# A change to a kernel

A Trainium2 kernel in raw Bass. Each change is traced through the code before it is run; then its result is given, and at the end why.

## The inputs

The reference program's inputs, by name, type and shape:

~~~text
x: float32 [16, 256, 256]
ctx_1024: float32 [16, 256, 256]
L0_attn_w_qkv: float32 [256, 768]
L0_attn_w_o: float32 [256, 256]
L0_xattn_Wq: float32 [256, 256]
L0_xattn_bq: float32 [256]
L0_xattn_Wk: float32 [256, 256]
L0_xattn_bk: float32 [256]
L0_xattn_Wv: float32 [256, 256]
L0_xattn_bv: float32 [256]
L0_xattn_Wo: float32 [256, 256]
L0_xattn_bo: float32 [256]
L0_ffn_w_gate: int32 [768, 256]
L0_ffn_w_up: int32 [768, 256]
L0_ffn_w_down: int32 [256, 768]
~~~

## The kernel

This version passes the check below. Parts that the changes do not touch are left out, as marked.

~~~python
from contextlib import ExitStack
import concourse.bass as bass
from concourse import mybir
P = 128
SEQS, SEQ, D = 16, 256, 256
HEADS, HD = 16, 16
HIDDEN = 768
GROUP = 2
TOK = GROUP * SEQ
TT = TOK // P
GROUPS = SEQS // GROUP
DK = D // P
HK = HIDDEN // P
PAIRS = HEADS // 2
SLOT = P // 2
MAX_ROW = 3 * HD
VW = 32
SELECT_AT = {("q", "hi"): HD, ("k", "hi"): 0, ("q", "lo"): 4 * P + HD, ("k", "lo"): 4 * P + 3 * HD}
SELECTS = 8 * P + 3 * HD
EPS = 1e-5
MASKED = -1e30
QSCALE = 1.0 / 127.0
SELF_SCALE = 1.0 / 16.0
CROSS_SCALE = 1.0 / 4.0
WEIGHTS = ["sq", "sk", "sv", "so", "cq", "ck", "cv", "co"]
BANKS = 3
PROBS = 6
SCORE_LEAD = 22
WEIGH_LAG = 2
MAXIMA_AT = 2
NORMALISE_AT, TURN_AT, OUTPUT_AT, NORM_AT = 1, 4, 6, 9
STAGES = {"c0": 0, "c1": 1, "s0": 2, "s1": 3}
def stacks_of(what, first=0, last=PAIRS):
    return [("stack", what, t) for t in range(first, last)]
X_SIDE = ([("transpose", "x", 0), ("transpose", "x", 1), ("project", "sq", 0), ("project", "sq", 1), ("value", "sv", 0)]
          + stacks_of("sq") + [("project", "sk", 0), ("project", "sk", 1), ("value", "sv", 1)] + stacks_of("sk"))
CTX_SIDE = [("transpose", "ctx", 0), ("transpose", "ctx", 1)]
CTX_KEYS = [("project", "ck", 0), ("project", "ck", 1)]
CTX_TAIL = [("value", "cv", 0), ("value", "cv", 1)] + stacks_of("ck", 0, 6)
X1_SIDE = ([("transpose", "x1", 0), ("transpose", "x1", 1)] + stacks_of("ck", 6) + [("project", "cq", 0), ("project", "cq", 1)]
           + stacks_of("cq", 0, 1))
BOTH_SIDES = (stacks_of("cq", 1, 3) + [("transpose", "x", 0)] + stacks_of("cq", 3, 4) + [("transpose", "x", 1)]
              + stacks_of("cq", 4, 5) + [("project", "sq", 0)] + stacks_of("cq", 5, 7) + [("value", "sv", 0)]
              + stacks_of("cq", 7, 8) + [("project", "sq", 1)]
              + stacks_of("sq") + [("project", "sk", 0), ("project", "sk", 1), ("value", "sv", 1)] + stacks_of("sk"))
FFN = [("transpose", "x2", 0), ("transpose", "x2", 1)]
for _k in range(HK):
    FFN += [("gate", "", _k), ("up", "", _k)] + ([("split", "", _k - 1)] if _k else [])
FFN += [("split", "", HK - 1)]
DOWN = [("down", "", 0), ("down", "", 1)]
NORM_Y = [("norm", "y0", 0), ("norm", "y1", 0)]
FREE = ("split", "norm", "gather")
def attention_steps(stages, early, late, tail):
    steps, total, late_from = [], HEADS * len(stages), None
    early, late, tail = list(early), list(late), list(tail)
    if "c1" not in stages:
        late_from = HEADS + SCORE_LEAD
    elif "s0" not in stages:
        tail, late = tail + late, []
    end = total + SCORE_LEAD + WEIGH_LAG
    for n in range(end + NORM_AT):
        if n < total:
            steps.append(("scores", stages[n // HEADS], n % HEADS))
        if n < total and n % HEADS == HEADS - 1 and stages[n // HEADS][0] == "s":
            steps.append(("gather", stages[n // HEADS], 0))
        j = (n - HEADS - MAXIMA_AT) // HEADS
        if n >= HEADS + MAXIMA_AT and (n - HEADS - MAXIMA_AT) % HEADS == 0 and j < len(stages):
            steps.append(("maxima", stages[j], 0))
        m = n - SCORE_LEAD
        if 0 <= m < total:
            steps.append(("exps", stages[m // HEADS], m % HEADS))
        w = m - WEIGH_LAG
        if 0 <= w < total and w % 4 == 3:
            steps.append(("weigh", stages[w // HEADS], w % HEADS // 4))
        j, after = (w - (HEADS - 1)) // HEADS, (w - (HEADS - 1)) % HEADS
        if w >= HEADS - 1 and j < len(stages):
            st = stages[j]
            if after == NORMALISE_AT:
                steps += [("normalise", st, 0), ("normalise", st, 1)]
            if after == TURN_AT:
                steps.append(("turn", st, 0))
            if after == OUTPUT_AT:
                steps.append(("output", st, 0))
            if after == NORM_AT:
                steps.append(("norm", st, 0))
                if st == "c1":
                    late_from = n + 1
        if early:
            steps.append(early.pop(0))
        elif late_from is not None and n >= late_from:
            if not late and n >= end and st == "s1":
                late, tail = tail, []
            if late:
                steps.append(late.pop(0))
                while late and late[0][0] in FREE:
                    steps.append(late.pop(0))
    return steps + late + tail
def drained_by(step):
    kind, what, n = step
    if kind == "stack":
        return "act" if what != "sk" or n % 2 == 0 else "dve"
    return "act" if (kind, what) == ("value", "sv") else "dve"
def signals(step):
    kind, what, n = step
    out = {}
    if kind not in FREE + ("scores", "exps", "weigh"):
        out["made"] = 1
        out["drained_" + drained_by(step)] = 1
    if kind in ("transpose", "project", "turn", "gate"):
        out["high"] = 1
    if kind == "scores":
        out["scores"] = out["row_max"] = 1
    if kind == "maxima":
        out["max_sent"] = 32
    if kind == "gather":
        out["neg_max"] = 2
    if kind == "exps":
        out["logits"] = out["exps"] = 1
        out["masked"] = 1 if what[0] == "s" else 0
    if kind == "weigh":
        out["summed"] = out["unweighed"] = 1
    if kind == "normalise":
        out["dve_own"] = 1
    if kind in ("output", "down"):
        out["dve_own"], out["stats"], out["pool_own"], out["rstd"] = 1, 2, 1, 1
    if kind == "norm":
        out[{"s": "x1", "c": "x2", "y": "y"}[what[0]]] = 2
    if kind == "split":
        out["hidden_high"] = out["hidden"] = 1
    if (kind, what[:1]) == ("norm", "y"):
        out["stored"] = 16
    if (kind, n) == ("transpose", 0) and what in ("x", "x1"):
        out["residual_" + what] = 1
    if (kind, n) == ("transpose", 0) and what in ("x", "ctx"):
        out["loaded_" + what] = 16
    return out
PROLOGUE = X_SIDE + attention_steps(["s0", "s1"], [], CTX_SIDE + CTX_KEYS, CTX_TAIL)
BODY = X1_SIDE + attention_steps(["c0", "c1", "s0", "s1"], BOTH_SIDES, FFN + CTX_SIDE + DOWN + CTX_KEYS + NORM_Y, CTX_TAIL)
EPILOGUE = X1_SIDE + attention_steps(["c0", "c1"], stacks_of("cq", 1), FFN + DOWN + NORM_Y, [])
NAMES = sorted({name for table in (BODY, EPILOGUE) for step in table for name in signals(step)})
class Tally:
    def __init__(self):
        self.start = {name: 0 for name in NAMES}
        self.local = dict(self.start)
        self.marks = {}
    def enter(self, turn):
        self.marks = {}
        for name in NAMES:
            total = {t: sum(signals(s).get(name, 0) for s in t_steps) for t, t_steps in (("p", PROLOGUE), ("b", BODY))}
            self.start[name] = turn * total["b"] + total["p"]
            self.local[name] = 0
    def now(self, name):
        return self.start[name] + self.local[name]
    def passed(self, step):
        for name, n in signals(step).items():
            self.local[name] += n
            self.marks[step, name] = self.now(name)
    def after(self, step, name):
        return self.marks.get((step, name), self.start[name])
    def slot(self, name):
        return self.local[name] % 2
    def bank(self):
        return self.local["made"] % BANKS
def wait_for(eng, sem, value):
    if not (isinstance(value, int) and value <= 0):
        eng.wait_ge(sem, value)
def decoder_layer(nc, x, ctx_in, weights, w_gate_up, w_down, bias_qk, bias_vo, selectors, ident_in, mask_in, out):
    f32, f32r, bf16, i32 = mybir.dt.float32, mybir.dt.float32r, mybir.dt.bfloat16, mybir.dt.int32
    ALU, ACT, AX = mybir.AluOpType, mybir.ActivationFunctionType, mybir.AxisListType.X
    stack = ExitStack()
    with stack:
        def sb(name, shape, dt=f32):
            return stack.enter_context(nc.sbuf_tensor(name, shape, dt))
# ... lines 174 to 187 left out
        x1 = sb("x1", [P, TT, D])
# ... lines 189 to 191 left out
        p_hi = sb("p_hi", [P, DK, TOK], f32r)
        p_lo = sb("p_lo", [P, DK, TOK], f32r)
        stacks = {w: sb("stack_" + w, [P, PAIRS, TOK], f32r) for w in ("sq", "sk", "cq", "ck")}
        h_hi, h_lo = stacks["cq"], stacks["ck"]
# ... lines 196 to 207 left out
        hidden = sb("hidden", [P, 2, TOK])
# ... lines 209 to 212 left out
        general = stack.enter_context(nc.psum_tensor("general", [P, BANKS, 512], f32))
        score = stack.enter_context(nc.psum_tensor("score", [P, 2, 512], f32))
        logit = stack.enter_context(nc.psum_tensor("logit", [P, 2, 512], f32))
        summed = stack.enter_context(nc.psum_tensor("summed", [P, 2, SEQ], f32))
        sem = {name: stack.enter_context(nc.semaphore(name)) for name in NAMES}
        consts_in = stack.enter_context(nc.semaphore("consts_in"))
        staged = [stack.enter_context(nc.semaphore(f"staged{n}")) for n in range(6)]
        unstaged = stack.enter_context(nc.semaphore("unstaged"))
        prepared = stack.enter_context(nc.semaphore("prepared"))
        waited = stack.enter_context(nc.semaphore("waited"))
        lot_hi = stack.enter_context(nc.semaphore("lot_hi"))
        block = stack.enter_context(nc.Block())
        def group_rows(dram, g):
            return dram.rearrange("(g t p) d -> g p t d", t=TT, p=P)[g]
        def feature_bias(what, j):
            return {"cq": b_qk[:, j:j + 1], "ck": b_qk[:, 2 + j:3 + j]}.get(what, 0.0)
        def head_index(h):
            return (h % 2) * PAIRS + h // 2
        def apart(eng):
            eng.sem_inc(waited, 1)
        def tables(eng, tally, walk):
            walk(PROLOGUE, 0, None)
            with eng.Fori(0, GROUPS - 1) as i:
                tally.enter(i)
                walk(BODY, i + 1, i)
            tally.enter(GROUPS - 1)
            walk(EPILOGUE, None, GROUPS - 1)
        stage = [values["sv"][:].rearrange("p a b c -> p (a b c)"), values["cv"][:].rearrange("p a b c -> p (a b c)")]
        LOTS = [(weights[:, 0:2048], 2048, f32), (weights[:, 2048:4096], 2048, f32), (w_gate_up[:, 0:1536], 1536, i32),
                (w_gate_up[:, 1536:3072], 1536, i32), (w_down, 1536, i32), (selectors, SELECTS, f32)]
        @block.sync
        def _(sp):
            for dst, src in ((ident, ident_in), (probs[:, 0, 0:P], mask_in), (b_qk, bias_qk), (b_vo, bias_vo)):
                sp.dma_start(dst[:], src).then_inc(consts_in, 16)
            for n, (src, cols, dt) in enumerate(LOTS):
                if n >= 2:
                    sp.wait_ge(unstaged, n - 1)
                sp.dma_start(stage[n % 2][:, 0:cols].bitcast(dt), src).then_inc(staged[n], 16)
            tally = Tally()
            sp.sem_inc(sem["stored"], 1)
            sp.dma_start(x_in[:], group_rows(x, 0)).then_inc(sem["loaded_x"], 16)
            sp.dma_start(ctx[:], group_rows(ctx_in, 0)).then_inc(sem["loaded_ctx"], 16)
            def walk(steps, front, back):
                for step in steps:
                    kind, what, n = step
                    if (kind, what, n) == ("transpose", "x", 1):
                        sp.wait_ge(sem["made"], tally.now("made") + 1)
                        apart(sp)
                        sp.wait_ge(sem["residual_x"], tally.now("residual_x"))
                        apart(sp)
                        sp.dma_start(x_in[:], group_rows(x, (front + 1) % GROUPS)).then_inc(sem["loaded_x"], 16)
                    if (kind, what, n) == ("transpose", "ctx", 1):
                        sp.wait_ge(sem["made"], tally.now("made") + 1)
                        apart(sp)
                        sp.dma_start(ctx[:], group_rows(ctx_in, (front + 1) % GROUPS)).then_inc(sem["loaded_ctx"], 16)
                    if kind == "maxima":
                        b = int(what[1])
                        q = stacks[what[0] + "q"]
                        sp.wait_ge(sem["drained_dve"], tally.now("drained_dve") + 1)
                        for s in range(2):
                            row = s * SLOT + MAX_ROW
                            sp.dma_start(q[row:row + 1, :, b * SEQ:(b + 1) * SEQ].bitcast(f32),
                                         max_t[s * PAIRS:(s + 1) * PAIRS, :].bitcast(f32)).then_inc(sem["max_sent"], 16)
                    if (kind, what[:1]) == ("norm", "y"):
                        t = 2 * int(what[1])
                        sp.wait_ge(sem["y"], tally.now("y") + 2)
                        apart(sp)
                        sp.dma_start(group_rows(out, back)[:, t:t + 2, :], r2[:, t:t + 2, :]).then_inc(sem["stored"], 16)
                    tally.passed(step)
            tables(sp, tally, walk)
            sp.wait_ge(sem["loaded_x"], tally.now("loaded_x") + 16)
            sp.wait_ge(sem["loaded_ctx"], tally.now("loaded_ctx") + 16)
            sp.wait_ge(sem["stored"], tally.now("stored") + 1)
        @block.tensor
        def _(pe):
            pe.wait_ge(consts_in, 64)
            pe.wait_ge(prepared, 1)
            tally = Tally()
            def split_matmuls(dst, lhs, rhs):
                terms = [(l, r, k) for k in range(DK) for l, r in ((lhs[0], rhs[0]), (lhs[1], rhs[0]), (lhs[0], rhs[1]))]
                for n, (l, r, k) in enumerate(terms):
                    last = nc.tensor.matmul(dst, l(k), r(k), start=(n == 0), stop=(n == len(terms) - 1))
                return last
            def walk(steps, front, back):
                drains = []
                for step in steps:
                    kind, what, n = step
                    if "made" in signals(step):
                        bank = general[:, tally.bank(), :]
                        if len(drains) >= BANKS:
                            pe.wait_ge(sem[drains[-BANKS][0]], drains[-BANKS][1])
                        elif steps is not PROLOGUE:
                            pe.wait_ge(sem["drained_dve"], tally.start["drained_dve"])
                            pe.wait_ge(sem["drained_act"], tally.start["drained_act"])
                        by = "drained_" + drained_by(step)
                        drains.append((by, tally.now(by) + 1))
                    if kind == "transpose":
                        src = {"x": x_in, "x1": x1, "ctx": ctx, "x2": r2}[what]
                        if what in ("x", "ctx"):
                            name = "loaded_" + what
                            pe.wait_ge(sem[name], tally.now(name) + (16 if n == 0 else 0))
                        else:
                            pe.wait_ge(sem[what], tally.now(what))
                        for tt in range(TT):
                            last = nc.tensor.transpose(bank[:, tt * P:(tt + 1) * P], src[:, tt, n * P:(n + 1) * P], ident[:])
                        last.then_inc(sem["made"], 1)
                    if kind in ("project", "value"):
                        src = {"sq": "x", "sk": "x", "sv": "x", "cq": "x1", "ck": "ctx", "cv": "ctx"}[what]
                        pe.wait_ge(sem["drained_dve"], tally.after(("transpose", src, 1), "drained_dve"))
                        w = WEIGHTS.index(what)
                        if kind == "project":
# ... lines 324 to 327 left out
                        else:
                            for m in range(2):
                                tok = slice((2 * n + m) * P, (2 * n + m + 1) * P)
                                last = split_matmuls(bank[:, m * D:(m + 1) * D],
                                                     [lambda k, t_=t_: t_[:, k, tok] for t_ in (t_hi, t_lo)],
                                                     [lambda k, w_=w_: w_[:, w, k, :] for w_ in (w_hi, w_lo)])
                        last.then_inc(sem["made"], 1)
                    if kind == "stack":
                        j = n // 4
                        pe.wait_ge(sem["drained_dve"], tally.after(("project", what, j), "drained_dve"))
                        high, low = (SELECT_AT[what[1], part] + P * (n % 4) for part in ("hi", "lo"))
                        nc.tensor.matmul(bank, select[:, high:high + P], p_hi[:, j, :], start=True, stop=False)
                        nc.tensor.matmul(bank, select[:, low:low + P], p_lo[:, j, :],
                                         start=False, stop=True).then_inc(sem["made"], 1)
                    if kind == "scores":
                        b, rows, t = int(what[1]), slice((n % 2) * SLOT, (n % 2 + 1) * SLOT), n // 2
                        q, k = stacks[what[0] + "q"], stacks[what[0] + "k"]
                        base = b * SEQ
                        if n < 2 * PAIRS:
                            for w in ("q", "k"):
                                made = ("stack", what[0] + w, t)
                                by = "drained_" + drained_by(made)
                                pe.wait_ge(sem[by], tally.after(made, by))
                        wait_for(pe, sem["row_max"], tally.now("row_max") - 1)
                        bank = score[:, tally.slot("scores"), :]
                        if what[0] == "c":
# ... lines 354 to 356 left out
                        else:
# ... lines 358 to 362 left out
                            last = nc.tensor.matmul(diagonal, ident_bf[:], causal[:].unsqueeze(1).broadcast_to([P, 2, P]),
                                                    start=False, stop=True, skip_group_check=True)
                        last.then_inc(sem["scores"], 1)
                    if kind == "maxima":
                        if what[0] == "s":
                            pe.wait_ge(sem["neg_max"], tally.after(("gather", what, 0), "neg_max"))
                        else:
                            pe.wait_ge(sem["row_max"], tally.after(("scores", what, HEADS - 1), "row_max"))
                        for qt in range(2):
                            last = nc.tensor.transpose(bank[0:HEADS, qt * P:(qt + 1) * P], neg_max[:, STAGES[what] % 2, qt, :], ident[:])
                        last.then_inc(sem["made"], 1)
                    if kind == "exps":
                        b, rows, t = int(what[1]), slice((n % 2) * SLOT, (n % 2 + 1) * SLOT), n // 2
                        q, k = stacks[what[0] + "q"], stacks[what[0] + "k"]
                        base = b * SEQ
                        if n == 0:
                            pe.wait_ge(sem["max_sent"], tally.after(("maxima", what, 0), "max_sent"))
                        wait_for(pe, sem["exps"], tally.now("exps") - 1)
                        bank = logit[:, tally.slot("logits"), :]
                        nc.tensor.matmul(bank[:, 0:SEQ], k[rows, t, base:base + P], q[rows, t, base:base + SEQ], start=True, stop=True)
# ... lines 383 to 389 left out
                    if kind == "weigh":
                        b, v = int(what[1]), values[what[0] + "v"]
                        if n == 0:
                            for part in range(2):
                                made = ("value", what[0] + "v", part)
                                by = "drained_" + drained_by(made)
                                pe.wait_ge(sem[by], tally.after(made, by))
                        ready = "masked" if what[0] == "s" else "exps"
                        pe.wait_ge(sem[ready], tally.after(("exps", what, 4 * n + 3), ready))
                        wait_for(pe, sem["unweighed"], tally.now("unweighed") - 1)
                        for kt in range(2):
                            first_q = P if (kt == 1 and what[0] == "s") else 0
# ... lines 402 to 408 left out
                    if kind == "normalise":
                        pe.wait_ge(sem["unweighed"], tally.after(("weigh", what, 3), "unweighed"))
                        for g in range(4):
                            last = nc.tensor.transpose(bank[:, g * P:(g + 1) * P], o_un[:, g, n * P:(n + 1) * P], ident[:])
                        last.then_inc(sem["made"], 1)
                    if kind == "turn":
                        pe.wait_ge(sem["drained_dve"], tally.after(("normalise", what, 1), "drained_dve"))
                        for k in range(DK):
                            for tt in range(2):
                                last = nc.tensor.transpose(bank[:, k * SEQ + tt * P:k * SEQ + (tt + 1) * P],
                                                           o_tok[:, tt, k * P:(k + 1) * P], ident[:])
                        last.then_inc(sem["made"], 1)
                    if kind == "output":
                        pe.wait_ge(sem["drained_dve"], tally.after(("turn", what, 0), "drained_dve"))
                        w = WEIGHTS.index(what[0] + "o")
                        for m in range(2):
# ... lines 425 to 428 left out
                        last.then_inc(sem["made"], 1)
                    if kind in ("gate", "up"):
                        pe.wait_ge(sem["drained_dve"], tally.after(("transpose", "x2", 1), "drained_dve"))
# ... lines 432 to 435 left out
                        last.then_inc(sem["made"], 1)
                    if kind == "down":
                        pe.wait_ge(sem["hidden"], tally.after(("split", "", HK - 1), "hidden"))
# ... lines 439 to 444 left out
                        last.then_inc(sem["made"], 1)
# ... lines 446 to 451 left out
        def _(act):
            act.wait_ge(consts_in, 64)
            act.wait_ge(prepared, 1)
            tally = Tally()
            def walk(steps, front, back):
                for step in steps:
                    kind, what, n = step
                    bank = general[:, tally.bank(), :]
                    if kind in ("transpose", "project", "turn"):
                        act.wait_ge(sem["made"], tally.now("made") + 1)
                        if kind == "turn":
                            nc.scalar.activation(o_hi[:].rearrange("p k t -> p (k t)"), bank, ACT.Identity).then_inc(sem["high"], 1)
                        elif kind == "transpose":
                            nc.scalar.activation(t_hi[:, n, :], bank, ACT.Identity).then_inc(sem["high"], 1)
                        else:
                            nc.scalar.activation(p_hi[:, n, :], bank, ACT.Identity,
                                                 bias=feature_bias(what, n)).then_inc(sem["high"], 1)
                    if kind == "stack" and drained_by(step) == "act":
                        act.wait_ge(sem["made"], tally.now("made") + 1)
                        nc.scalar.activation(stacks[what][:, n, :], bank, ACT.Identity,
                                             bias=b_qk[:, 4:5] if what[1] == "k" else 0.0).then_inc(sem["drained_act"], 1)
                    if (kind, what) == ("value", "sv"):
                        act.wait_ge(sem["made"], tally.now("made") + 1)
                        nc.scalar.copy(values["sv"][:, 2 * n:2 * n + 2, :, 0:HD],
                                       bank.rearrange("p (t h d) -> p t h d", t=2, h=HEADS)).then_inc(sem["drained_act"], 1)
                    if kind == "exps":
                        width = 2 * SEQ if what[0] == "c" else SEQ + P
                        act.wait_ge(sem["logits"], tally.now("logits") + 1)
                        nc.scalar.activation(probs[:, tally.local["exps"] % PROBS, 0:width], logit[:, tally.slot("logits"), 0:width], ACT.Exp,
                                             scale=CROSS_SCALE if what[0] == "c" else SELF_SCALE).then_inc(sem["exps"], 1)
                    if kind == "weigh":
                        act.wait_ge(sem["summed"], tally.now("summed") + 1)
                        nc.scalar.copy(o_un[:, n, :], summed[:, n % 2, :]).then_inc(sem["unweighed"], 1)
                    if kind == "gate":
                        act.wait_ge(sem["made"], tally.now("made") + 1)
                        nc.scalar.activation(tanh[:, n % 2, :], bank, ACT.Tanh, scale=0.5 * QSCALE).then_inc(sem["high"], 1)
                    if kind == "split":
                        act.wait_ge(sem["drained_dve"], tally.after(("up", "", n), "drained_dve"))
                        nc.scalar.copy(h_hi[:, n, :], hidden[:, n % 2, :]).then_inc(sem["hidden_high"], 1)
                    tally.passed(step)
            tables(act, tally, walk)
        @block.vector
        def _(dve):
            dve.wait_ge(consts_in, 64)
            nc.vector.tensor_copy(ident_bf[:], ident[:])
            nc.vector.tensor_copy(causal[:], probs[:, 0, 0:P])
# ... lines 498 to 500 left out
            for n, (_, cols, dt) in enumerate(LOTS):
                dve.wait_ge(staged[n], 16)
                src = stage[n % 2][:, 0:cols].bitcast(dt)
                if n < 2:
                    part = slice(n * cols, (n + 1) * cols)
                    nc.vector.tensor_copy(w_hi2[:, part], src).then_inc(lot_hi, 1)
                    dve.wait_ge(lot_hi, n + 1)
                    nc.vector.tensor_tensor(w_lo2[:, part], src, w_hi2[:, part].bitcast(f32), ALU.subtract).then_inc(unstaged, 1)
                else:
                    dst = [gate_up2[:, 0:1536], gate_up2[:, 1536:3072], down_w[:].rearrange("p k d -> p (k d)"),
                           select[:]][n - 2]
                    nc.vector.tensor_copy(dst, src).then_inc(unstaged, 1)
            dve.wait_ge(unstaged, len(LOTS))
            for n, w in enumerate(("sv", "cv")):
                nc.vector.memset(values[w][:, :, :, HD + 1:VW], 0.0)
# ... lines 516 to 518 left out
            def own(ins):
                own_done[0] += 1
                ins.then_inc(sem["dve_own"], 1)
                dve.wait_ge(sem["dve_own"], tally.now("dve_own") + own_done[0])
            own_done = [0]
            def normalise_stats(rows, which, first):
                for m in range(2):
                    last = nc.vector.bn_stats(bn[:, m, :], rows[:, first + m, :])
                    if m == 1:
                        own(last)
                        apart(dve)
                for m in range(2):
                    last = nc.vector.bn_aggr(norms[which][:, first + m, :], bn[:, m, :])
                    last.then_inc(sem["stats"], 1)
            def walk(steps, front, back):
                for step in steps:
# ... lines 535 to 538 left out
                    if mine and kind != "maxima":
                        dve.wait_ge(sem["made"], tally.now("made") + 1)
                    if kind in ("transpose", "project", "turn"):
                        dve.wait_ge(sem["high"], tally.now("high") + 1)
                        if kind == "turn":
                            nc.vector.tensor_tensor(o_lo[:].rearrange("p k t -> p (k t)"), bank,
                                                    o_hi[:].rearrange("p k t -> p (k t)").bitcast(f32), ALU.subtract).then_inc(sem["drained_dve"], 1)
                        elif kind == "transpose":
                            nc.vector.tensor_tensor(t_lo[:, n, :], bank, t_hi[:, n, :].bitcast(f32), ALU.subtract).then_inc(sem["drained_dve"], 1)
                        else:
                            nc.vector.scalar_tensor_tensor(out=p_lo[:, n, :], in0=bank, scalar=feature_bias(what, n),
                                                           in1=p_hi[:, n, :].bitcast(f32), op0=ALU.add,
                                                           op1=ALU.subtract).then_inc(sem["drained_dve"], 1)
                    if kind == "stack" and mine:
                        if what[1] == "k":
                            ins = nc.vector.tensor_scalar(stacks[what][:, n, :], bank, b_qk[:, 4:5], None, ALU.add)
                        else:
                            ins = nc.vector.tensor_copy(stacks[what][:, n, :], bank)
                        ins.then_inc(sem["drained_dve"], 1)
                    if (kind, what) == ("value", "cv"):
                        nc.vector.tensor_tensor(values["cv"][:, 2 * n:2 * n + 2, :, 0:HD],
                                                bank.rearrange("p (t h d) -> p t h d", t=2, h=HEADS),
                                                b_vo[:, 0, :].rearrange("p (h d) -> p h d", h=HEADS).unsqueeze(1).broadcast_to([P, 2, HEADS, HD]),
                                                ALU.add).then_inc(sem["drained_dve"], 1)
                    if kind == "scores":
                        dve.wait_ge(sem["scores"], tally.now("scores") + 1)
                        bank, at, par = score[:, tally.slot("scores"), :], head_index(n), STAGES[what] % 2
                        if what[0] == "c":
# ... lines 567 to 571 left out
                    if kind == "gather":
                        par = STAGES[what] % 2
                        dve.wait_ge(sem["row_max"], tally.after(("scores", what, HEADS - 1), "row_max"))
                        nc.vector.tensor_copy(neg_max[:, par, 0, :], row_max[:, par, 0, :]).then_inc(sem["neg_max"], 1)
                        nc.vector.tensor_tensor(neg_max[:, par, 1, :], row_max[:, par, 1, :], row_max[:, par, 2, :],
                                                ALU.min).then_inc(sem["neg_max"], 1)
                    if kind == "maxima":
                        dve.wait_ge(sem["made"], tally.now("made") + 1)
                        wait_for(dve, sem["max_sent"], tally.now("max_sent"))
                        nc.vector.tensor_copy(max_t[:], bank[0:HEADS, 0:SEQ]).then_inc(sem["drained_dve"], 1)
                    if kind == "normalise":
                        heads = bank.rearrange("p (h c) -> p h c", c=VW)
                        own(nc.vector.reciprocal(inv[:, n, :], heads[:, :, HD]))
                        nc.vector.tensor_tensor(o_tok[:, n, :].rearrange("p (h d) -> p h d", d=HD), heads[:, :, 0:HD],
                                                inv[:, n, :].unsqueeze(2).broadcast_to([P, HEADS, HD]), ALU.mult).then_inc(sem["drained_dve"], 1)
                    if kind == "output":
                        b, which = int(what[1]), "x1" if what[0] == "s" else "x2"
                        rows = r1 if what[0] == "s" else r2
                        res = "residual_x" if what[0] == "s" else "residual_x1"
                        dve.wait_ge(sem[res], tally.now(res))
                        ins = nc.vector.tensor_tensor(rows[:, 2 * b:2 * b + 2, :], bank.rearrange("p (t d) -> p t d", t=2),
                                                      rows[:, 2 * b:2 * b + 2, :], ALU.add)
                        ins.then_inc(sem["drained_dve"], 1)
                        dve.wait_ge(sem["drained_dve"], tally.now("drained_dve") + 1)
                        normalise_stats(rows, which, 2 * b)
                    if kind == "gate":
                        if n >= 1:
                            dve.wait_ge(sem["drained_dve"], tally.after(("up", "", n - 1), "drained_dve"))
                        dve.wait_ge(sem["high"], tally.now("high") + 1)
                        nc.vector.scalar_tensor_tensor(out=gated[:], in0=tanh[:, n % 2, :], scalar=1.0, in1=bank,
                                                       op0=ALU.add, op1=ALU.mult).then_inc(sem["drained_dve"], 1)
                    if kind == "up":
                        dve.wait_ge(sem["drained_dve"], tally.after(("gate", "", n), "drained_dve"))
                        if n >= 2:
                            dve.wait_ge(sem["hidden"], tally.after(("split", "", n - 2), "hidden"))
                        nc.vector.tensor_tensor(hidden[:, n % 2, :], gated[:], bank, ALU.mult).then_inc(sem["drained_dve"], 1)
                    if kind == "down":
                        rows = r2[:, 2 * n:2 * n + 2, :]
                        nc.vector.scalar_tensor_tensor(out=rows, in0=bank.rearrange("p (t d) -> p t d", t=2), scalar=0.5 * QSCALE ** 3,
                                                       in1=rows, op0=ALU.mult, op1=ALU.add).then_inc(sem["drained_dve"], 1)
                        dve.wait_ge(sem["drained_dve"], tally.now("drained_dve") + 1)
                        normalise_stats(r2, "y", 2 * n)
                    if kind == "norm":
                        dst, rows, which = {"s": (x1, r1, "x1"), "c": (r2, r2, "x2"), "y": (r2, r2, "y")}[what[0]]
                        made = ("down", "", int(what[1])) if what[0] == "y" else ("output", what, 0)
                        dve.wait_ge(sem["rstd"], tally.after(made, "rstd"))
                        for t in range(2 * int(what[1]), 2 * int(what[1]) + 2):
                            nc.vector.tensor_scalar(dst[:, t, :], rows[:, t, :], norms[which][:, t, 0:1], rstds[which][:, t:t + 1],
                                                    ALU.subtract, ALU.mult).then_inc(sem[which], 1)
                    tally.passed(step)
            tables(dve, tally, walk)
        @block.gpsimd
        def _(pool):
            pool.wait_ge(prepared, 1)
            tally = Tally()
            def own(ins):
                own_done[0] += 1
                ins.then_inc(sem["pool_own"], 1)
                pool.wait_ge(sem["pool_own"], tally.now("pool_own") + own_done[0])
                apart(pool)
            own_done = [0]
            def inverse_deviation(which, first):
                pool.wait_ge(sem["stats"], tally.now("stats") + 2)
                apart(pool)
                v, two = ve[which], slice(first, first + 2)
                own(nc.gpsimd.tensor_scalar(v[:, two], norms[which][:, two, 1], EPS, None, ALU.add))
                nc.gpsimd.tensor_tensor(rstds[which][:, two], v[:, two], half[:], ALU.pow).then_inc(sem["rstd"], 1)
            def walk(steps, front, back):
                for step in steps:
                    kind, what, n = step
                    own_done[0] = 0
                    if (kind, n) == ("transpose", 0) and what == "x":
                        pool.wait_ge(sem["loaded_x"], tally.now("loaded_x") + 16)
                        wait_for(pool, sem["x1"], tally.now("x1"))
                        apart(pool)
                        nc.gpsimd.tensor_copy(r1[:], x_in[:]).then_inc(sem["residual_x"], 1)
                    if (kind, n) == ("transpose", 0) and what == "x1":
                        pool.wait_ge(sem["x1"], tally.now("x1"))
                        pool.wait_ge(sem["stored"], tally.now("stored") + 1)
                        apart(pool)
                        nc.gpsimd.tensor_tensor(r2[:], x1[:], b_vo[:, 1, :].unsqueeze(1).broadcast_to([P, TT, D]),
                                                ALU.add).then_inc(sem["residual_x1"], 1)
                    if kind == "exps" and what[0] == "s":
                        pool.wait_ge(sem["exps"], tally.now("exps") + 1)
                        apart(pool)
                        blocks = probs[:, tally.local["exps"] % PROBS, :].rearrange("p (a b) -> p a b", a=2)[:, :, 0:P]
                        nc.gpsimd.affine_select(out=blocks, in_=blocks, compare_op=ALU.is_ge, fill=0.0, base=0,
                                                pattern=[[0, 2], [1, P]], channel_multiplier=-1).then_inc(sem["masked"], 1)
                    if kind == "output":
                        inverse_deviation("x1" if what[0] == "s" else "x2", 2 * int(what[1]))
                    if kind == "down":
                        inverse_deviation("y", 2 * n)
                    if kind == "split":
                        pool.wait_ge(sem["hidden_high"], tally.now("hidden_high") + 1)
                        apart(pool)
                        nc.gpsimd.tensor_tensor(h_lo[:, n, :], hidden[:, n % 2, :], h_hi[:, n, :].bitcast(f32),
                                                ALU.subtract).then_inc(sem["hidden"], 1)
                    tally.passed(step)
            tables(pool, tally, walk)
def _constants():
    import numpy as np
    places = {("q", "hi"): (0, 1), ("q", "lo"): (2,), ("k", "hi"): (1, 2), ("k", "lo"): (0,)}
    sel = np.zeros((P, SELECTS), np.float32)
    for which, blocks in places.items():
        for head in range(P // HD):
            for d in range(HD):
                for blk in blocks:
                    sel[head * HD + d, SELECT_AT[which] + head // 2 * P + head % 2 * SLOT + blk * HD + d] = 1.0
    row = np.arange(P)
    mask = np.where(row[None, :] > row[:, None], MASKED, 0.0).astype(np.float32)
    one_row = (row % SLOT == MAX_ROW).astype(np.float32)[:, None]
    return sel, np.eye(P, dtype=np.float32), mask, one_row
def kernel(**inputs):
# ... lines 685 to 689 left out
    def rows(w):
        return w.reshape(-1, P, w.shape[1]).transpose(1, 0, 2)
# ... lines 692 to 704 left out
    for name, value in laid.items():
        value = np.ascontiguousarray(value)
        arrays[name + "_dram"] = value
        args.append(nc.dram_tensor(name + "_dram", value.shape, _mybir.dt.from_np(value.dtype), kind="ExternalInput").ap())
    y = nc.dram_tensor("y_dram", (SEQS * SEQ, D), _mybir.dt.float32, kind="ExternalOutput").ap()
# ... lines 710 to 713 left out
~~~

## The check

Each version is built for the chip and then run in the instruction-level simulator with its race detector on. The run must end, and the outputs must be finite and agree with the reference within bounds. A version can fail by a data race, a semaphore race, a deadlock, NaN or inf, wrong values, a read of memory that it has not written, or a refusal by the build. The simulator fills memory that was never written with NaN and refuses most reads of bytes that still belong to an earlier tile.

## Change 1, to the kernel above

~~~diff
--- before.py
+++ after.py
@@ -25,8 +25,9 @@
 WEIGHTS = ["sq", "sk", "sv", "so", "cq", "ck", "cv", "co"]
 BANKS = 3
 PROBS = 6
-SCORE_LEAD = 22
+SCORE_LEAD = 23
 WEIGH_LAG = 2
+PRODUCTS_LEAD = 2
 MAXIMA_AT = 2
 NORMALISE_AT, TURN_AT, OUTPUT_AT, NORM_AT = 1, 4, 6, 9
 STAGES = {"c0": 0, "c1": 1, "s0": 2, "s1": 3}
@@ -35,28 +36,26 @@
 X_SIDE = ([("transpose", "x", 0), ("transpose", "x", 1), ("project", "sq", 0), ("project", "sq", 1), ("value", "sv", 0)]
           + stacks_of("sq") + [("project", "sk", 0), ("project", "sk", 1), ("value", "sv", 1)] + stacks_of("sk"))
 CTX_SIDE = [("transpose", "ctx", 0), ("transpose", "ctx", 1)]
-CTX_KEYS = [("project", "ck", 0), ("project", "ck", 1)]
-CTX_TAIL = [("value", "cv", 0), ("value", "cv", 1)] + stacks_of("ck", 0, 6)
-X1_SIDE = ([("transpose", "x1", 0), ("transpose", "x1", 1)] + stacks_of("ck", 6) + [("project", "cq", 0), ("project", "cq", 1)]
-           + stacks_of("cq", 0, 1))
-BOTH_SIDES = (stacks_of("cq", 1, 3) + [("transpose", "x", 0)] + stacks_of("cq", 3, 4) + [("transpose", "x", 1)]
+CTX_PRODUCTS = [("value", "cv", 0), ("value", "cv", 1), ("project", "ck", 0), None, None, ("project", "ck", 1)]
+NORM_Y = [("norm", "y0", 0), ("norm", "y1", 0)]
+X1_TURNED = [("transpose", "x1", 0), ("transpose", "x1", 1)] + stacks_of("ck", 0, 1)
+X1_SIDE = ([("residual", "x1", 0)] + stacks_of("ck", 1, 6) + [("project", "cq", 0)] + stacks_of("ck", 6, 7)
+           + [("project", "cq", 1)] + stacks_of("ck", 7) + stacks_of("cq", 0, 2))
+BOTH_SIDES = (stacks_of("cq", 2, 3) + [("transpose", "x", 0)] + stacks_of("cq", 3, 4) + [("transpose", "x", 1)]
               + stacks_of("cq", 4, 5) + [("project", "sq", 0)] + stacks_of("cq", 5, 7) + [("value", "sv", 0)]
               + stacks_of("cq", 7, 8) + [("project", "sq", 1)]
               + stacks_of("sq") + [("project", "sk", 0), ("project", "sk", 1), ("value", "sv", 1)] + stacks_of("sk"))
 FFN = [("transpose", "x2", 0), ("transpose", "x2", 1)]
 for _k in range(HK):
     FFN += [("gate", "", _k), ("up", "", _k)] + ([("split", "", _k - 1)] if _k else [])
-FFN += [("split", "", HK - 1)]
+LAST_SPLIT = [("split", "", HK - 1)]
 DOWN = [("down", "", 0), ("down", "", 1)]
-NORM_Y = [("norm", "y0", 0), ("norm", "y1", 0)]
-FREE = ("split", "norm", "gather")
-def attention_steps(stages, early, late, tail):
+FREE = ("split", "norm", "gather", "residual")
+def attention_steps(stages, early, late, products=()):
     steps, total, late_from = [], HEADS * len(stages), None
-    early, late, tail = list(early), list(late), list(tail)
+    early, late, products = list(early), list(late), list(products)
     if "c1" not in stages:
         late_from = HEADS + SCORE_LEAD
-    elif "s0" not in stages:
-        tail, late = tail + late, []
     end = total + SCORE_LEAD + WEIGH_LAG
     for n in range(end + NORM_AT):
         if n < total:
@@ -87,14 +86,13 @@
                     late_from = n + 1
         if early:
             steps.append(early.pop(0))
-        elif late_from is not None and n >= late_from:
-            if not late and n >= end and st == "s1":
-                late, tail = tail, []
-            if late:
+        elif late and late_from is not None and n >= late_from:
+            steps.append(late.pop(0))
+            while late and late[0][0] in FREE:
                 steps.append(late.pop(0))
-                while late and late[0][0] in FREE:
-                    steps.append(late.pop(0))
-    return steps + late + tail
+        if products and n >= end - PRODUCTS_LEAD:
+            steps.append(products.pop(0))
+    return [step for step in steps + late if step]
 def drained_by(step):
     kind, what, n = step
     if kind == "stack":
@@ -129,14 +127,14 @@
         out["hidden_high"] = out["hidden"] = 1
     if (kind, what[:1]) == ("norm", "y"):
         out["stored"] = 16
-    if (kind, n) == ("transpose", 0) and what in ("x", "x1"):
+    if kind == "residual" or (kind, what, n) == ("transpose", "x", 0):
         out["residual_" + what] = 1
     if (kind, n) == ("transpose", 0) and what in ("x", "ctx"):
         out["loaded_" + what] = 16
     return out
-PROLOGUE = X_SIDE + attention_steps(["s0", "s1"], [], CTX_SIDE + CTX_KEYS, CTX_TAIL)
-BODY = X1_SIDE + attention_steps(["c0", "c1", "s0", "s1"], BOTH_SIDES, FFN + CTX_SIDE + DOWN + CTX_KEYS + NORM_Y, CTX_TAIL)
-EPILOGUE = X1_SIDE + attention_steps(["c0", "c1"], stacks_of("cq", 1), FFN + DOWN + NORM_Y, [])
+PROLOGUE = X_SIDE + attention_steps(["s0", "s1"], [], CTX_SIDE, CTX_PRODUCTS) + X1_TURNED
+BODY = X1_SIDE + attention_steps(["c0", "c1", "s0", "s1"], BOTH_SIDES, FFN + CTX_SIDE + LAST_SPLIT, CTX_PRODUCTS) + DOWN + X1_TURNED + NORM_Y
+EPILOGUE = X1_SIDE + attention_steps(["c0", "c1"], stacks_of("cq", 2), FFN + LAST_SPLIT) + DOWN + NORM_Y
 NAMES = sorted({name for table in (BODY, EPILOGUE) for step in table for name in signals(step)})
 class Tally:
     def __init__(self):
@@ -161,6 +159,17 @@
         return self.local[name] % 2
     def bank(self):
         return self.local["made"] % BANKS
+def vector_order(steps):
+    out, held = [], None
+    for step in steps:
+        if held and step[0] not in ("exps", "weigh"):
+            out += [step, held] if step[0] == "scores" else [held, step]
+            held = None
+        elif step[0] in ("transpose", "project", "turn"):
+            held = step
+        else:
+            out.append(step)
+    return out + ([held] if held else [])
 def wait_for(eng, sem, value):
     if not (isinstance(value, int) and value <= 0):
         eng.wait_ge(sem, value)
@@ -230,13 +239,13 @@
             return (h % 2) * PAIRS + h // 2
         def apart(eng):
             eng.sem_inc(waited, 1)
-        def tables(eng, tally, walk):
-            walk(PROLOGUE, 0, None)
+        def tables(eng, tally, walk, order=list):
+            walk(order(PROLOGUE), 0, None)
             with eng.Fori(0, GROUPS - 1) as i:
                 tally.enter(i)
-                walk(BODY, i + 1, i)
+                walk(order(BODY), i + 1, i)
             tally.enter(GROUPS - 1)
-            walk(EPILOGUE, None, GROUPS - 1)
+            walk(order(EPILOGUE), None, GROUPS - 1)
         stage = [values["sv"][:].rearrange("p a b c -> p (a b c)"), values["cv"][:].rearrange("p a b c -> p (a b c)")]
         LOTS = [(weights[:, 0:2048], 2048, f32), (weights[:, 2048:4096], 2048, f32), (w_gate_up[:, 0:1536], 1536, i32),
                 (w_gate_up[:, 1536:3072], 1536, i32), (w_down, 1536, i32), (selectors, SELECTS, f32)]
@@ -301,7 +310,7 @@
                         bank = general[:, tally.bank(), :]
                         if len(drains) >= BANKS:
                             pe.wait_ge(sem[drains[-BANKS][0]], drains[-BANKS][1])
-                        elif steps is not PROLOGUE:
+                        elif back is not None:
                             pe.wait_ge(sem["drained_dve"], tally.start["drained_dve"])
                             pe.wait_ge(sem["drained_act"], tally.start["drained_act"])
                         by = "drained_" + drained_by(step)
@@ -619,7 +628,7 @@
                             nc.vector.tensor_scalar(dst[:, t, :], rows[:, t, :], norms[which][:, t, 0:1], rstds[which][:, t:t + 1],
                                                     ALU.subtract, ALU.mult).then_inc(sem[which], 1)
                     tally.passed(step)
-            tables(dve, tally, walk)
+            tables(dve, tally, walk, vector_order)
         @block.gpsimd
         def _(pool):
             pool.wait_ge(prepared, 1)
@@ -645,7 +654,7 @@
                         wait_for(pool, sem["x1"], tally.now("x1"))
                         apart(pool)
                         nc.gpsimd.tensor_copy(r1[:], x_in[:]).then_inc(sem["residual_x"], 1)
-                    if (kind, n) == ("transpose", 0) and what == "x1":
+                    if kind == "residual":
                         pool.wait_ge(sem["x1"], tally.now("x1"))
                         pool.wait_ge(sem["stored"], tally.now("stored") + 1)
                         apart(pool)
~~~

### Trace

**Step 1. The hunks in order.**
- Constants: `SCORE_LEAD` 22 to 23 and `PRODUCTS_LEAD = 2`. This shifts exps and weigh against scores (`score`, `logit`, `probs`).
- Step tables: `CTX_PRODUCTS` replaces `CTX_KEYS`/`CTX_TAIL`. `X1_TURNED` and `X1_SIDE` are rebuilt, touching `t_hi/t_lo`, `p_hi/p_lo`, `stacks["ck"]` and `stacks["cq"]`. `LAST_SPLIT` is separate, and "residual" becomes a free step.
- `attention_steps`: no `tail`; `products` pop from `end - PRODUCTS_LEAD`, and `None` entries are filtered.
- `signals`: `residual_x1` moves to the residual step.
- PROLOGUE, BODY and EPILOGUE are recomposed.
- `vector_order` is added and passed through `tables` for the vector engine.
- Tensor engine: `steps is not PROLOGUE` becomes `back is not None`.
- Pool: the `r2` fill is keyed on `kind == "residual"`.

**Step 2. Late and product timing in BODY.** With four stages, `total` = 64 and `end` = 64+23+2 = 89. The c1 norm has w = 31+9 = 40, hence n = 65, so `late_from` = 66. The non-free late steps are 2+12 for FFN and 2 for `CTX_SIDE`, popped at n = 66 to 81. Products begin at n = 87. Does a product read `t_hi` before ctx is turned? No: both ctx transposes lie at n = 80 and 81, and a product waits on `tally.after(("transpose", src, 1), "drained_dve")`. The early list has 30 entries and is exhausted by n = 29. The two `None` entries only space out the pops; the final list comprehension removes them.

**Step 3. Does `vector_order` break counts or cause a cycle?** A transpose, project or turn is held past exps and weigh, and past at most one scores. Those kinds add nothing to `made`, `drained_dve` or `high`, so `tally.now("made") + 1` and `bank` are the same when the held step runs. On the tensor engine the scores step waits on stack drains and on `row_max` of earlier scores. A stack that followed the held step would have forced `out += [held, step]` first. Scores taken before held therefore never needs the held drain. A gather or maxima also flushes the held step first. No cycle follows from these lines.

**Step 4. `back is not None`.** `order(PROLOGUE)` makes a copy, so the old identity test would have changed meaning. `back` is `None` only in the first walk, so the start waits appear in body and epilogue as before.

**Step 5. Residual.** On Pool, residual is the first BODY step, with `stored` local at 0. It waits for start + 1, and the initial `sp.sem_inc(sem["stored"], 1)` supplies the 1, so all earlier stores have finished before `r2` is overwritten. `x1` is complete by `pool.wait_ge(sem["x1"], tally.now("x1"))`. The c outputs read `residual_x1` after the increment: `tally.now("residual_x1")` counts the residual passed earlier in the table. That closes.

**Step 6. `X1_TURNED` at the end of BODY.** The x1 transposes follow `DOWN` and the products. ScalarE overwrites `t_hi` only after `made` of a transpose, and matmuls complete in program order per the Trainium skill's TensorE page, so the `project ck` reads of `t_hi` are over. `stack ck 0` overwrites `h_lo[:, 0]`, whose readers are the down matmuls, also earlier in the same order. That is safe.

**Step 7. `X1_SIDE` against `p_hi` and `p_lo`.** The tensor order at the first body trip is:

ck 1, 2, 3, 4, 5; `project cq 0`; ck 6; `project cq 1`; ck 7; cq 0, 1.

The stack step has `j = n // 4` and reads `p_hi[:, j, :]` and `p_lo[:, j, :]`:
- ck 1 to 3 read plane 0; ck 4 and 5 read plane 1.
- `project cq 0` replaces plane 0 through `p_hi[:, n, :]` with n = 0. All plane-0 ck readers (0 to 3) are earlier, so this one is fine.
- ck 6 reads plane 1, still ck data.
- `project cq 1` replaces plane 1, n = 1.
- ck 7 has j = 7 // 4 = 1, so it reads plane 1 after that projection was issued.

The question is whether anything keeps the ck data in plane 1 until ck 7, or orders the two accesses.

**Step 8. The waits around ck 7.** Writer on ScalarE: `act.wait_ge(sem["made"], tally.now("made") + 1)`, then `nc.scalar.activation(p_hi[:, n, :], bank, ACT.Identity, ...)`. That wait needs only the projection's own matmuls, issued before ck 7. Writer on VectorE: `scalar_tensor_tensor(out=p_lo[:, n, :], ...)` after `high`.

Reader on the tensor engine has two waits. The first is the bank wait on `drains[-3]`. Behind ck 7 lie `project cq 1`, ck 6 and `project cq 0`, so it awaits only the vector drain of `project cq 0`. The second is `tally.after(("project", "ck", 1), "drained_dve")`. `enter` cleared `marks`, and `project ck 1` comes later in BODY, so this returns `self.start["drained_dve"]`, long met. Neither wait covers `drained_dve` of `project cq 1`. In the other direction, ScalarE's wait cannot cover ck 7, whose `made` increment comes one later.

The ScalarE write of `p_hi[:, 1, :]` and the TensorE read by ck 7 are thus unordered on every schedule, and likewise for `p_lo`. The old table had `stacks_of("ck", 6)` wholly before both projections. The project lines are left out in part, but they precede ck 7 and cannot guard its later read.

**Step 9. Consequence for values.** If the write lands first, `stacks["ck"][:, 7, :]` holds query features of the last two heads instead of keys. An order between the two in that direction would be wrong values, but no order exists, so the race detector sees it first.

**Step 10. Remaining places.** EPILOGUE uses the same `X1_SIDE`, so the fault repeats there. `X1_SIDE` makes cq 0 and 1, then `BOTH_SIDES` starts at `stacks_of("cq", 2, 3)` and the epilogue at 2, so no pair is missed. `SCORE_LEAD` 23: maxima for stage j runs at n = 18+16j and its exps at 23+16j, and `max_sent` guards the row. The probs slot rotation follows `WEIGH_LAG`, which is unchanged.

**Step 11. Forecast.** The prologue is expected to run clean by the lines printed. In the first body trip, ck 7 reads plane 1 of `p_hi` and `p_lo` while ScalarE and VectorE write cq features there with no wait between. This is certain on every schedule and is met before any output comparison. The expected failure is a data race.

Verdict before the run: it fails with a data race (chance of passing: 3 in 100).

### Result

The version failed with a data race.

~~~text
RaceCondition: Single-core race (core 0)
WRITE(p_hi) without proper synchronization with prior op READ(p_hi) which is PE instruction #443, but this WRITE is only synchronized with PE instructions through #442.
Prior Instruction I-974 :  PE Matmult wait:S[drained_dve]>=R[PE_tmp_971] out=[dt.float32@general_set+1024:[[1536, 128], [1, 512]]] in=[dt.float32r@p_hi_set+512:[[1024, 128], [1, 512]], dt.float32r@select_set+384:[[1072, 128], [1, 128]]] start_tensor_calc=True stop_tensor_calc=False tile_size=(128, 128) tile_position=(0, 0) 
Current Instruction I-4853 : ACT Activation wait:S[made]>=R[Activation_tmp_4850] out=[dt.float32r@p_hi_set+512:[[1024, 128], [1, 512]]] in=[dt.float32@general_set+512:[[1536, 128], [1, 512]], dt.float32@b_qk_set+1:[[5, 128], [1, 1]], 1, 0] func=ActivationFunctionType.Identity  update:S[high]++1
~~~

## Trying a fix

Steps 7 and 8 found this. Prior I-974, PE #443, is ck 7's high matmul: `select_set+384` is `P * 3`, and `p_hi_set+512` is plane 1. Current I-4853 is ScalarE's drain of `project cq 1`, synchronized only through #442. Ck 7 must precede that projection.

~~~diff
--- before.py
+++ after.py
@@ -40,6 +40,6 @@
 NORM_Y = [("norm", "y0", 0), ("norm", "y1", 0)]
 X1_TURNED = [("transpose", "x1", 0), ("transpose", "x1", 1)] + stacks_of("ck", 0, 1)
-X1_SIDE = ([("residual", "x1", 0)] + stacks_of("ck", 1, 6) + [("project", "cq", 0)] + stacks_of("ck", 6, 7)
-           + [("project", "cq", 1)] + stacks_of("ck", 7) + stacks_of("cq", 0, 2))
+X1_SIDE = ([("residual", "x1", 0)] + stacks_of("ck", 1, 6) + [("project", "cq", 0)] + stacks_of("ck", 6)
+           + [("project", "cq", 1)] + stacks_of("cq", 0, 2))
 BOTH_SIDES = (stacks_of("cq", 2, 3) + [("transpose", "x", 0)] + stacks_of("cq", 3, 4) + [("transpose", "x", 1)]
               + stacks_of("cq", 4, 5) + [("project", "sq", 0)] + stacks_of("cq", 5, 7) + [("value", "sv", 0)]
~~~

With ck 6 and 7 ahead of `project cq 1`, the `made` count that both writers await covers every ck read of plane 1 of `p_hi` and `p_lo`. Body and epilogue share the table. Step counts and totals stay the same, and bank waits follow the table. The remaining risk is a second fault behind the first, in `vector_order`, the later `DOWN` or a left-out line; the printed orders show none. Chance of passing: 88 in 100.

The patched version passed the check.

The run confirms that nothing else in change 1 fails the check once ck 7, like ck 6 already, comes before `project cq 1`; it was not run on a chip. The patch cures the fault in body and epilogue, for `p_hi` and `p_lo` alike, through waits already there. It gives up only ck 7's place behind that projection. The move is one way to order the pair, not the only one: a wait of both writers that also covers ck 7's reads would order it too (not run).

## Why change 1 failed

The deciding rule, from the Trainium skill's architecture overview, is that engines run in parallel and synchronize only through semaphores. Before the change, `stacks_of("ck", 6)` stood ahead of both cq projections. Matmuls complete in program order (the skill's TensorE page), so the `made` wait of each writer covered those reads. A chip is exposed too: ck 7 can read cq features, depending on timing (not run).

The trace in hindsight. Steps 7 and 8 decided it, and they hold: the order of `X1_SIDE`, `j = 7 // 4 = 1`, two waits of the reader that miss the drain of `project cq 1`, and a `made` wait of the writers that stops one short of ck 7. The pair named there is the reported one.

Step 8 relied on left-out project lines only for their place before ck 7, which the message's #442 and #443 bear out. Step 3 did not see the left-out definition of `mine`, and step 6 took the reads of `h_lo` by `down` from left-out lines. The passing run is consistent with both but shows neither line. The failing run stopped before it could report the `p_lo` pair or the epilogue repeat; the patched version orders both by the same move.

To carry over. When a step table is reordered so that a producer for the next data is issued before a remaining consumer of a shared plane, map each consumer's index to its plane (here `n // 4`) and check that the overwriting engine's wait covers that consumer's read, by its own signal or by one ordered after it.
